# A change to a kernel

A Trainium2 kernel in raw Bass. Each change is traced through the code before it is run; then its result is given, and at the end why.

## The inputs

From the reference program:

~~~python
kernel_name = 'mk_gnn_ffn_d1_gnn_r8_1ee2d4'
~~~

The reference program's inputs, by name, type and shape:

~~~text
x: float32 [1250, 512]
src: int32 [41250]
dst: int32 [41250]
L0_gnn_wc: float32 [512, 512]
L0_gnn_wn: float32 [512, 512]
L0_gnn_bias: float32 [512]
L0_ffn_Wr: float32 [512, 8]
L0_ffn_br: float32 [8]
L0_ffn_W1: float32 [8, 512, 512]
L0_ffn_b1: float32 [8, 512]
L0_ffn_W2: float32 [8, 512, 512]
L0_ffn_b2: float32 [8, 512]
~~~

## The kernel

This version passes the check below. Parts that the changes do not touch are left out, as marked.

~~~python
import numpy as np
import concourse.bass as bass
from concourse import mybir
from contextlib import ExitStack
P = 128
H = 512
KC = H // P
N = 1250
E_EDGES = 41250
NEXP = 8
NT = -(-N // P)
LAST = N - (NT - 1) * P
NS = NT * P
ET = -(-E_EDGES // P)
TPC = 33
ETP = NT * TPC
GRP = 3
NG = TPC // GRP
SB = NT
MARGIN = 12
WIN = 28
WC = WIN * SB
QN = 32
QB = P // QN
QC = QN * SB
ROW = H + 2
TOKT = (N - NEXP) // P + NEXP
SLOTS = TOKT * P
PAD_SRC, PAD_DST = 16384, 8192
N_PAD_EDGES = ETP * P - E_EDGES
EPS = 1e-5
HB = NT // 2
TURN = 4
ROUNDS = -(-SB // TURN)
NPAY = 6
POOL_HOTS = 3
AHEAD = 4
ADJ_EXACT = 2048
ACT_TILES = [r for r in range(TPC) if (r + 1) * 20 // TPC > r * 20 // TPC]
ACT_TILES_0 = [r for r in range(TPC) if r % 8]
BASE = [P * r // TPC - MARGIN for r in range(TPC)]
def segments(r):
    out, d = [], BASE[r]
    while d < BASE[r] + WIN:
        c, q = d // P, d % P // QN
        end = min(BASE[r] + WIN, (d // QN + 1) * QN)
        out.append((c, q, (d - BASE[r]) * SB, (end - d) * SB, d % QN * SB))
        d = end
    return out
OPEN = {}
CLOSE = {}
for _r in range(TPC):
    for _c, _q, _, _, _ in segments(_r):
        OPEN.setdefault((_c, _q), _r)
        CLOSE[(_c, _q)] = _r
T_ID = 0
T_IOTA = T_ID + P
T_BASE = T_IOTA + WC // 2
T_EARLY = T_BASE + P
T_TRI = T_BASE + ETP
T_SMALL = T_TRI + P
T_PAD = T_SMALL + TOKT
T_PAY = T_PAD + NT
T_PLACE = T_PAY + NT * NPAY
T_DIFF = T_PLACE + NT * NEXP
T_TRI8 = T_DIFF + P
T_COLS = T_TRI8 + NEXP * NEXP
T_WIDE = HB * P
def tables():
    t = np.zeros((P, T_COLS + T_WIDE), np.float32)
    p = np.arange(P)
    t[:, T_ID:T_ID + P] = np.eye(P)
    t[:, T_TRI:T_TRI + P] = p[:, None] < p[None, :]
    t[:, T_IOTA:T_BASE] = np.arange(WC, dtype=np.float16).view(np.float32)
    t[:, T_SMALL:T_PAD] = np.arange(TOKT)
    t[:, T_BASE:T_BASE + ETP] = [SB * (P * i + b) for i in range(NT) for b in BASE]
    tok = P * np.arange(NT)[None, :] + p[:, None]
    t[:, T_PAD:T_PAD + NT] = tok >= N
    pay = np.zeros((P, NT, NPAY))
    pay[:, :, 0], pay[:, :, 1], pay[:, :, 2] = (tok - tok % P) * (tok < N), p[:, None] * (tok < N), tok < N
    t[:, T_PAY:T_PAY + NT * NPAY] = pay.reshape(P, -1)
    t[:, T_PLACE:T_DIFF] = (np.arange(NEXP) + NEXP - 1 + 8 * NEXP * (tok >= N)[:, :, None]).reshape(P, -1)
    d = np.eye(P) / 2 - np.eye(P, k=-1) / 2
    d[0, P - 1] = 0.5
    t[:, T_DIFF:T_DIFF + P] = d
    t[:, T_TRI8:T_COLS] = np.tril(np.ones((NEXP, NEXP)), -1).reshape(-1)
    t[:, T_COLS:] = np.arange(T_WIDE)
    return t
def wait_for(eng, sem, n):
    if not isinstance(n, int) or n > 0:
        eng.wait_ge(sem, n)
class Chain:
    def __init__(self, eng, sem, base=0):
        self.eng, self.sem, self.base, self.n = eng, sem, base, 0
    def link(self, ins):
        self.n += 1
        ins.then_inc(self.sem, 1)
        self.eng.wait_ge(self.sem, self.base + self.n)
def build(nc, x, src, dst, wc, wn, bias, Wr, br, W1, b1, W2, b2, tab, out):
    f32, bf16, f16, i32 = mybir.dt.float32, mybir.dt.bfloat16, mybir.dt.float16, mybir.dt.int32
    f32r = mybir.dt.float32r
    ALU, ACT, AX = mybir.AluOpType, mybir.ActivationFunctionType, mybir.AxisListType.X
    beta_rows = nc.dram_tensor("beta_rows", (NS, H), f32, kind="Internal").ap()
    node_rows = nc.dram_tensor("node_rows", (NS, ROW), f32, kind="Internal").ap()
    ctx = ExitStack()
    with ctx:
        def sb(name, shape, dt):
            return ctx.enter_context(nc.sbuf_tensor(name, shape, dt))
        def pb(name, shape, dt=f32):
            return ctx.enter_context(nc.psum_tensor(name, shape, dt))
        def sem(name):
            return ctx.enter_context(nc.semaphore(name))
        OH = P + WC
        with nc.sbuf_tensor("beta", [P, 2, NT, H], f32r) as beta:
            with nc.sbuf_tensor("ring", [P, TPC, OH], bf16) as ring:
                with nc.sbuf_tensor("lists", [P, 4 * ETP], f32) as lists:
# ... lines 117 to 121 left out
        with nc.sbuf_tensor("adj", [P, NT, NS], f16) as adj:
            with nc.sbuf_tensor("w_graph", [P, 2, KC, H], f32) as w_graph:
                pass
            with nc.sbuf_tensor("lhs", [P, 2, NT, P], f32r) as lhs:
# ... lines 126 to 137 left out
        X = xrow[:, :].rearrange("p (i c) -> p i c", i=NT)
# ... lines 139 to 158 left out
        onesb = sb("onesb", [P, P], bf16)
        onesf = sb("onesf", [P, P], f32)
        r0 = W1_LATE * KC * H
        raw = w1_sb[:, r0:r0 + 2 * 3 * P].bitcast(i32).rearrange("p (a c) -> p a c", a=2)
        rawf = w1_sb[:, r0 + 6 * P:r0 + 12 * P].rearrange("p (a c) -> p a c", a=2)
        lane_i = w1_sb[:, r0 + 12 * P:r0 + 15 * P].bitcast(i32)
        block_i = w1_sb[:, r0 + 16 * P:r0 + 19 * P].bitcast(i32)
# ... lines 166 to 190 left out
        def carve(n):
            used[0] += n
            assert used[0] <= NT * NS // 2 + 2 * KC * H
            return mid[:, used[0] - n:used[0]]
# ... lines 195 to 198 left out
        before = sb("before", [P, NEXP, NEXP], f32)
# ... lines 200 to 218 left out
        bankA = [pb(f"bankA{q}", [P, H]) for q in range(QB)]
# ... lines 220 to 235 left out
        S = {n: sem(n) for n in names}
# ... lines 237 to 240 left out
        def s(name):
            return S[name]
# ... lines 243 to 246 left out
        def _(sp):
            sp.dma_start(X[:, 0, 0:H], x[0:P, :]).then_inc(x_loaded[0], 16)
            def load_edges(c):
                for a, ids in enumerate((src, dst)):
                    sp.dma_start(raw[:, a, c * P:(c + 1) * P],
                                 ids[c * P * P:(c + 1) * P * P].rearrange("(t e) -> t e", e=P)).then_inc(edges_loaded[c], 16)
            def load_last_edges():
                full = (E_EDGES - 2 * P * P) // P
                at = (2 * P + full) * P
                sp.wait_ge(s("edge_pads_set"), 1)
                for a, ids in enumerate((src, dst)):
                    sp.dma_start(raw[0:full, a, 2 * P:3 * P],
                                 ids[2 * P * P:at].rearrange("(t e) -> t e", e=P)).then_inc(edges_loaded[2], 16)
                    sp.dma_start(raw[full:full + 1, a, 2 * P:2 * P + E_EDGES - at],
                                 ids[at:E_EDGES].rearrange("(t e) -> t e", t=1)).then_inc(edges_loaded[2], 16)
            load_edges(0)
            for c in range(KC):
# ... lines 264 to 277 left out
            def after_ring():
                for e in range(W1_LATE):
                    sp.dma_start(w1v[:, e], W1[e].rearrange("(k p) n -> p k n", p=P)).then_inc(s("w1_loaded"), 16)
                for e in range(W2_LATE, NEXP):
                    sp.dma_start(w2v[:, e], W2[e].rearrange("(k p) n -> p k n", p=P)).then_inc(s("w2_loaded"), 16)
            sp.wait_ge(s("flag_ready"), 1)
            slow = sp.value_load(flag_i[0:1, 0:1], min_val=0, max_val=1 << 30)
            def store_rows():
                with sp.Fori(0, NT) as i:
                    sp.wait_ge(s("x1_kept"), i + 1)
                    sp.wait_ge(s("rows_kept"), i + 1)
                    sp.dma_start(node_rows[bass.ds(i * P, P), :],
                                 X[:, bass.ds(i, 1), :].squeeze(1)).then_inc(s("rows_stored"), 16)
# ... lines 291 to 296 left out
                def store_beta(i):
                    sp.wait_ge(s("beta_whole"), i + 1)
                    sp.dma_start(beta_rows[bass.ds(i * P, P), :], whole_beta).then_inc(s("beta_stored"), 16)
# ... lines 300 to 305 left out
                if e == W2_LATE - 1:
                    sp.wait_ge(rows_got[AHEAD - 1], 16)
                sp.dma_start(w2v[:, e], W2[e].rearrange("(k p) n -> p k n", p=P)).then_inc(s("w2_loaded"), 16)
            sp.wait_ge(s("rows_stored"), 16 * NT)
            sp.dma_start(b2_b, b2.rearrange("e n -> (e n)").partition_broadcast(P)).then_inc(s("b2_loaded"), 16)
            sp.wait_ge(s("y_stored"), 16 * TOKT)
        @block.gpsimd
        def _(pool):
            pool.memset(eps[:, :], EPS).then_inc(s("consts_ready"), 1)
            pool.memset(raw[:, 0, 2 * P:3 * P], PAD_SRC)
            pool.memset(raw[:, 1, 2 * P:3 * P], PAD_DST).then_inc(s("edge_pads_set"), 1)
            pool.memset(onesb[:, :], 1.0)
            pool.memset(onesf[:, :], 1.0).then_inc(s("consts_ready"), 1)
            pool.wait_ge(s("wc_loaded"), 16)
            pool.dma_start(tabs[:, T_EARLY:T_COLS], tab[:, T_EARLY:T_COLS]).then_inc(s("more_tables"), 16)
            pool.dma_start(bias_b[:, :], bias.partition_broadcast(P)).then_inc(s("small_loaded"), 16)
            pool.dma_start(br_b[:, :], br.partition_broadcast(P)).then_inc(s("small_loaded"), 16)
            pool.dma_start(wr_sb[:, :, :], Wr.rearrange("(k p) n -> p k n", p=P)).then_inc(s("small_loaded"), 16)
            pool.dma_start(b1_rows[:, :], b1.rearrange("e (c p) -> (e c) p", p=P)).then_inc(s("small_loaded"), 16)
            def take_wait(took, col):
                pool.tensor_tensor(taker[:, col:col + 1], eps[:, :], eps[:, :], ALU.add).then_inc(took, 1)
            last_node, last_beta = pool.to_reg(N - 1), pool.to_reg(NS - 1)
            pool.wait_ge(s("small_loaded"), 64)
            with pool.Fori(0, NT) as i:
                pool.wait_ge(s("xn_ready"), i + 1)
                pool.tensor_tensor(X[:, bass.ds(i, 1), 0:H].squeeze(1), X[:, bass.ds(i, 1), 0:H].squeeze(1),
                                   bias_b[:, :], ALU.add).then_inc(s("bias_added"), 1)
            pool.wait_ge(s("flag_ready"), 1)
            slow = pool.value_load(flag_i[0:1, 0:1], min_val=0, max_val=1 << 30)
            with pool.If(slow == 0):
                pool.nop()
            with pool.Else():
                pool.wait_ge(s("beta_stored"), 16 * NT)
                pool.wait_ge(s("slow_lists"), 2)
                def gather(t, h):
                    wait_for(pool, s("edge_summed"), t + h * ETP)
                    pool.tensor_copy(gather_col[:, :], gather_at[:, bass.ds(t, 1)]).then_inc(s("col_ready"), 1)
                    wait_for(pool, s("took_slow"), t + h * ETP)
                    pool.wait_ge(s("col_ready"), t + (h * ETP + 1))
                    take_wait(s("took_slow"), 2)
                    pool.indirect_dma_start(got_row, None, beta_rows,
                                            bass.IndirectOffsetOnAxis(ap=gather_col[:, :], axis=0),
                                            bounds_check=last_beta, oob_is_err=False).then_inc(s("got_rows"), 16)
# ... lines 349 to 354 left out
            for i in range(POOL_HOTS):
                last = pool.tensor_scalar(lane_hot[:, i, :], iota16[:, 0:P], slot_lane_f[:, i:i + 1], None, ALU.is_equal)
            last.then_inc(s("lanes_ready"), 1)
            pool.wait_ge(s("rows_stored"), 16 * NT)
            pool.wait_ge(s("nodes_ready"), 1)
            for j in range(TOKT):
                pool.indirect_dma_start(rows[:, j, :], None, node_rows,
                                        bass.IndirectOffsetOnAxis(ap=node_i[:, j:j + 1], axis=0),
                                        bounds_check=last_beta, oob_is_err=False
                                        ).then_inc(rows_got[j] if j < AHEAD else s("later_rows"), 16)
            def store_result(j):
                wait_for(pool, s("took"), j)
                pool.wait_ge(s("y_ready"), j + 1)
                take_wait(s("took"), 1)
                pool.indirect_dma_start(out, bass.IndirectOffsetOnAxis(ap=row_at[:, :], axis=0), y_out, None,
                                        bounds_check=last_node, oob_is_err=False).then_inc(s("y_stored"), 16)
            store_result(0)
# ... lines 372 to 374 left out
        def _(act):
            def bank_evac(c, q):
                nc.scalar.activation(chunk[:, :, q * QN:(q + 1) * QN],
                                     bankA[q][:, 0:QC].rearrange("p (d s) -> p s d", s=SB), ACT.Copy,
                                     accum_out=bank_sums[:, bass.ds(c * QB + q, 1)]).then_inc(s("bank_out"), 1)
            def turned_evac(c, k):
                n = min(TURN, SB - k * TURN) * P
                act.wait_ge(s("turned"), c * ROUNDS + (k + 1))
                nc.scalar.copy(adj[:, bass.ds(c, 1), k * TURN * P:k * TURN * P + n].squeeze(1),
                               bankR[:, 0:n]).then_inc(s("turned_out"), 1)
            def widen(i, par, d0=0, d1=NT):
                nc.scalar.copy(lhs[:, par, d0:d1, :], adj[:, d0:d1, bass.ds(i * P, P)]).then_inc(s("lhs_ready"), 1)
            def stairs(i, g, first):
                if not first:
                    act.wait_ge(s("tiles_done"), i * NG + (g + 1 - NG))
                for r in range(g * GRP, (g + 1) * GRP):
                    if r in (ACT_TILES_0 if first else ACT_TILES):
                        last = nc.scalar.activation(ring[:, r, 0:P], iota16[:, 0:P], ACT.Sign, scale=-1.0,
                                                    bias=lane_half[:, bass.ds(i * TPC + r, 1)])
                last.then_inc(s("stairs_ready"), 1)
            def root(i):
                act.wait_ge(s("var_ready"), i + 1)
                nc.scalar.activation(std[:, :], mv[:, 1:2], ACT.Sqrt, bias=eps[:, 0:1]).then_inc(s("std_ready"), 1)
            def xT_copy(i):
                act.wait_ge(s("xT_turned"), i + 1)
                nc.scalar.copy(xT[:, :], bankT[:, :]).then_inc(s("xT_ready"), 1)
            act.dma_start(tabs[:, 0:T_EARLY], tab[:, 0:T_EARLY]).then_inc(s("tables_loaded"), 16)
            act.wait_ge(s("consts_ready"), 1)
            nc.scalar.activation(taker[:, 1:2], eps[:, 0:1], ACT.Sqrt)
            root(0)
            def lanes(c0, c1):
                act.wait_ge(s("edges_turned"), c1)
                nc.scalar.copy(lane_half[:, c0 * P:min(c1 * P, ETP)],
                               bankR[:, 0:min(c1 * P, ETP) - c0 * P]).then_inc(s("lanes_out"), 1)
            def body(i, first=False, final=False):
                def bank(q):
                    act.wait_ge(s("tiles_done"), i * NG + (CLOSE[(0, q)] // GRP + 1))
                    bank_evac(i, q)
                if first:
                    lanes(0, 1)
                    xT_copy(0)
                    act.wait_ge(s("lanes_out"), 1)
                    for g in range(4):
                        stairs(i, g, first)
                else:
                    if not final:
                        root(i + 1)
                    act.wait_ge(s("alpha_done"), i)
                    xT_copy(i)
                    act.wait_ge(s("tiles_done"), i * NG + (CLOSE[(-1, QB - 1)] // GRP + 1))
                    bank_evac(i - 1, QB - 1)
                    for g in range(2, 5):
                        stairs(i, g, first)
                    turned_evac(i - 1, 0)
                    stairs(i, 5, first)
                act.wait_ge(s("beta_done"), i + 1)
                nc.scalar.copy(beta[:, 0, bass.ds(i, 1), :].squeeze(1), bankB[:, :]).then_inc(s("beta_hi"), 1)
                if first:
                    lanes(1, 3)
                    stairs(i, 4, first)
                    stairs(i, 5, first)
                stairs(i, 6, first)
                if first:
                    root(1)
                if not first:
                    turned_evac(i - 1, 1)
                stairs(i, 7, first)
                stairs(i, 8, first)
                stairs(i, 9, first)
                stairs(i, 10, first)
                if not first:
                    turned_evac(i - 1, 2)
                if final:
                    act.wait_ge(s("alpha_done"), NT)
                    act.wait_ge(s("turned_out"), ROUNDS * (NT - 1))
                    widen(0, 0, 0, NT - 1)
                bank(0)
                bank(1)
                if first:
                    act.wait_ge(s("lanes_out"), 2)
                if not final:
                    stairs(i + 1, 0, False)
                    stairs(i + 1, 1, False)
                bank(2)
            body(0, True)
            with act.Fori(1, NT - 1) as i:
                body(i)
            body(NT - 1, final=True)
            act.wait_ge(s("tiles_done"), NT * NG)
            bank_evac(NT - 1, QB - 1)
            turned_evac(NT - 1, 0)
            act.wait_ge(s("turned_out"), ROUNDS * (NT - 1) + 1)
# ... lines 467 to 470 left out
            def second_norm(i):
                act.wait_ge(s("var2_ready"), i + 1)
                nc.scalar.activation(std2[:, :], mv2[:, 1:2], ACT.Sqrt, bias=eps[:, 0:1]).then_inc(s("std2_ready"), 1)
                nc.scalar.copy(X[:, bass.ds(i, 1), 0:H].squeeze(1), part[:, :]).then_inc(s("x1_kept"), 1)
                act.wait_ge(s("xn2_turned"), i + 1)
                wait_for(act, s("logits_done"), i)
                nc.scalar.copy(xT[:, :], bankT[:, :]).then_inc(s("xT2_ready"), 1)
            act.wait_ge(s("flag_ready"), 1)
            slow = act.value_load(flag_i[0:1, 0:1], min_val=0, max_val=1 << 30)
            with act.If(slow == 0):
                def block_out(i, par, final=False):
                    if not final:
                        act.wait_ge(s("sums_done"), i + 1)
                        widen(i + 2, par)
                    second_norm(i)
                block_out(0, 0)
                block_out(1, 1)
                with act.Fori(1, NT // 2 - 1) as m:
                    for par in range(2):
                        block_out(m * 2 + par, par)
                block_out(NT - 2, 0, final=True)
                block_out(NT - 1, 1, final=True)
            with act.Else():
                second_norm(0)
# ... lines 495 to 499 left out
            def xs_evac(j):
                act.wait_ge(s("xs_turned"), j + 1)
                nc.scalar.copy(xT[:, :], bankT[:, :]).then_inc(s("xs_out"), 1)
            def relu(j):
                act.wait_ge(s("h_turned"), j + 1)
                act.wait_ge(s("b1col_ready"), j + 1)
                for c in range(KC):
                    last = nc.scalar.activation(hidT[:, c * P:(c + 1) * P], bankC[:, c * P:(c + 1) * P], ACT.Relu,
                                                bias=b1_col[:, c:c + 1])
                last.then_inc(s("hT_ready"), 1)
# ... lines 510 to 515 left out
        def _(dve):
            V = nc.vector
            ch = Chain(dve, s("dve_pre"))
            V.memset(X[96:P, NT - 1, 0:H], 0.0).then_inc(s("pad_rows_zero"), 1)
            dve.wait_ge(x_loaded[0], 16)
            V.bn_stats(stats[:, :], X[:, 0, 0:H]).then_inc(s("stats_ready"), 1)
            dve.wait_ge(s("stats_ready"), 1)
            V.bn_aggr(mv[:, :], stats[:, :]).then_inc(s("var_ready"), 1)
            def edge_parts(c0, c1):
                for c in range(c0, c1):
                    dve.wait_ge(edges_loaded[c], 16 * (4 if c == 2 else 2))
                at = slice(c0 * P, c1 * P)
                V.tensor_scalar(lane_i[:, at], raw[:, 0, at], P - 1, None, ALU.bitwise_and)
                ch.link(V.tensor_scalar(block_i[:, at], raw[:, 0, at], 7, None, ALU.arith_shift_right))
                V.tensor_scalar(rawf[:, 0, at], lane_i[:, at], 0.5, None, ALU.add)
                V.scalar_tensor_tensor(rawf[:, 1, at], raw[:, 1, at], float(SB), block_i[:, at], ALU.mult,
                                       ALU.add).then_inc(s("edges_float"), 1)
            def keys(c0, c1):
                dve.wait_ge(s("edges_turned"), c1)
                end = min(c1 * P, ETP)
                if c0 == 0:
                    V.tensor_tensor(key[:, 0:P], bankC[:, 0:P], tabs[:, T_BASE:T_EARLY],
                                    ALU.subtract).then_inc(s("keys_out"), 1)
                else:
                    V.tensor_copy(key[:, P:ETP], bankC[:, 0:ETP - P]).then_inc(s("keys_out"), 1)
            def rest_of_tables():
                dve.wait_ge(s("more_tables"), 16)
                V.tensor_copy(trib[:, :], tabs[:, T_TRI:T_TRI + P])
                V.tensor_copy(pay[:, :, :], tabs[:, T_PAY:T_PAY + NT * NPAY].rearrange("p (i v) -> p i v", i=NT))
                V.tensor_copy(diff[:, :], tabs[:, T_DIFF:T_DIFF + P]).then_inc(s("casts_ready"), 1)
                V.tensor_tensor(key[:, P:ETP], key[:, P:ETP], tabs[:, T_EARLY:T_TRI],
                                ALU.subtract).then_inc(s("keys_out"), 1)
            edge_parts(0, 1)
            dve.wait_ge(s("std_ready"), 1)
            V.reciprocal(rstd[:, :], std[:, :]).then_inc(s("rstd_ready"), 1)
            dve.wait_ge(s("rstd_ready"), 1)
            V.tensor_scalar(xn[:, :], X[:, 0, 0:H], mv[:, 0:1], rstd[:, :], ALU.subtract,
                            ALU.mult).then_inc(s("xn_ready"), 1)
            dve.wait_ge(s("tables_loaded"), 16)
            keys(0, 1)
            dve.wait_ge(s("lanes_out"), 1)
            dve.wait_ge(s("keys_out"), 1)
            def add_alpha(i):
                dve.wait_ge(s("alpha_done"), i + 1)
                dve.wait_ge(s("bias_added"), i + 1)
                V.tensor_tensor(X[:, bass.ds(i, 1), 0:H].squeeze(1), X[:, bass.ds(i, 1), 0:H].squeeze(1),
                                bankC[:, :], ALU.add).then_inc(s("alpha_added"), 1)
            def body(i, first=False, second=False, final=False):
                on_act = ACT_TILES_0 if first else ACT_TILES
                late = 4 if first else 0
                if second:
                    dve.wait_ge(s("keys_out"), 2)
                    dve.wait_ge(s("lanes_out"), 2)
                for g in range(NG):
                    if not first:
                        dve.wait_ge(s("tiles_done"), i * NG + (g + 1 - NG))
                    if g == 1 + late and not final:
                        dve.wait_ge(s("stats_ready"), i + 2)
                        dve.wait_ge(s("xn_ready"), i + 1)
                    for r in range(g * GRP, (g + 1) * GRP):
                        if r not in on_act:
                            V.tensor_scalar(ring[:, r, 0:P], iota16[:, 0:P], lane_half[:, bass.ds(i * TPC + r, 1)], 0.5,
                                            ALU.is_le, ALU.subtract)
                        last = V.tensor_scalar(ring[:, r, P:OH], iota16[:, :], key[:, bass.ds(i * TPC + r, 1)],
                                               1.0 if r in on_act else 2.0, ALU.is_equal, ALU.mult)
                    last.then_inc(s("hot_ready"), 1)
                    if first and g == 3:
                        edge_parts(1, 3)
                    if first and g == 6:
                        keys(1, 3)
                    if second and g == 1:
                        rest_of_tables()
                    if g == late:
                        if first:
                            dve.wait_ge(x_loaded[1], 16)
                        if not final:
                            V.bn_stats(stats[:, :], X[:, bass.ds(i + 1, 1), 0:H].squeeze(1)).then_inc(s("stats_ready"), 1)
                    if g == 1 + late and not final:
                        V.bn_aggr(mv[:, :], stats[:, :]).then_inc(s("var_ready"), 1)
                    if g == 2 and not first:
                        add_alpha(i - 1)
                    if g == 3 + late and not final:
                        dve.wait_ge(s("std_ready"), i + 2)
                        V.reciprocal(rstd[:, :], std[:, :]).then_inc(s("rstd_ready"), 1)
                    if g == 4 + late and not final:
                        dve.wait_ge(s("rstd_ready"), i + 2)
                        dve.wait_ge(s("xT_turned"), i + 1)
                        V.tensor_scalar(xn[:, :], X[:, bass.ds(i + 1, 1), 0:H].squeeze(1), mv[:, 0:1], rstd[:, :],
                                        ALU.subtract, ALU.mult).then_inc(s("xn_ready"), 1)
                    if g == 7 and second:
                        dve.wait_ge(s("keys_out"), 3)
                        ch.link(V.tensor_scalar(missed, key, float(WC), None, ALU.is_ge))
                        ch.link(V.scalar_tensor_tensor(missed, key, 0.0, missed, ALU.is_lt, ALU.add))
                        V.tensor_reduce(checks[:, 0:1], missed, AX, ALU.add).then_inc(s("lists_checked"), 1)
                    if g == 9:
                        dve.wait_ge(s("beta_hi"), i + 1)
                        V.tensor_tensor(beta[:, 1, bass.ds(i, 1), :].squeeze(1), bankB[:, :],
                                        beta[:, 0, bass.ds(i, 1), :].squeeze(1), ALU.subtract).then_inc(s("beta_rest"), 1)
            body(0, first=True)
            dve.wait_ge(x_loaded[2], 16)
            body(1, second=True)
            for i in range(3, NT):
                dve.wait_ge(x_loaded[i], 16)
            with dve.Fori(2, NT - 1) as i:
                body(i)
            body(NT - 1, final=True)
            add_alpha(NT - 1)
            dve.wait_ge(s("bank_out"), NT * QB)
            ch.link(V.tensor_reduce(count[:, :], bank_sums[:, :], AX, ALU.max))
            V.tensor_scalar(checks[:, 1:2], count[:, :], float(ADJ_EXACT), None, ALU.is_ge).then_inc(s("sums_checked"), 1)
            dve.wait_ge(s("checks_summed"), 1)
            ch.link(V.tensor_reduce(flag_f[:, :], bankB[:, 0:2], AX, ALU.add))
            V.tensor_scalar(flag_i[:, :], flag_f[:, :], float(N_PAD_EDGES), None, ALU.subtract).then_inc(s("flag_ready"), 1)
            dve.wait_ge(s("b1_turned"), 1)
            V.tensor_copy(b1T[:, :], bankC[:, 0:NEXP * KC]).then_inc(s("b1_ready"), 1)
            def second_norm(i, ch):
                ch.link(V.bn_stats(stat2[:, :], part[:, :]))
                V.tensor_copy(taker[:, 0:1], stat2[:, 0:1])
                V.bn_aggr(mv2[:, 0:2], stat2[:, :]).then_inc(s("var2_ready"), 1)
                dve.wait_ge(s("std2_ready"), i + 1)
                ch.link(V.reciprocal(mv2[:, 1:2], std2[:, :]))
                wait_for(dve, s("xn2_turned"), i)
                V.tensor_scalar(xn[:, :], part[:, :], mv2[:, 0:1], mv2[:, 1:2], ALU.subtract, ALU.mult).then_inc(s("xn2_ready"), 1)
                V.tensor_copy(X[:, bass.ds(i, 1), H:H + 2].squeeze(1), mv2[:, :]).then_inc(s("rows_kept"), 1)
            dve.wait_ge(s("flag_ready"), 1)
            slow = dve.value_load(flag_i[0:1, 0:1], min_val=0, max_val=1 << 30)
            with dve.If(slow == 0):
                def graph_out(i, par):
                    c = Chain(dve, s("dve_fast"), i * 4)
                    Xi = X[:, bass.ds(i, 1), 0:H].squeeze(1)
                    dve.wait_ge(s("counts_done"), i + 1)
                    c.link(V.tensor_tensor(count[:, :], bankA[2 + par][:, 0:1], padding[:, bass.ds(i, 1)], ALU.add))
                    c.link(V.reciprocal(rcount[:, :], count[:, :]))
                    dve.wait_ge(s("sums_done"), i + 1)
                    wait_for(dve, s("x1_kept"), i)
                    V.scalar_tensor_tensor(part[:, :], bankA[par][:, :], rcount[:, 0:1], Xi, ALU.mult, ALU.add).then_inc(s("x1_ready"), 1)
                    dve.wait_ge(s("x1_ready"), i + 1)
                    second_norm(i, c)
                    assert c.n == 4
                graph_out(0, 0)
                graph_out(1, 1)
                with dve.Fori(1, NT // 2) as m:
                    for par in range(2):
                        graph_out(m * 2 + par, par)
            with dve.Else():
                dve.wait_ge(s("lhs_ready"), 3)
                def rejoin(i):
                    wait_for(dve, s("beta_stored"), i * 16)
                    V.tensor_tensor(whole_beta, beta[:, 0, bass.ds(i, 1), :].squeeze(1),
                                    beta[:, 1, bass.ds(i, 1), :].squeeze(1), ALU.add).then_inc(s("beta_whole"), 1)
# ... lines 666 to 675 left out
                c.link(V.tensor_tensor(block_f, block_f, src_rel, ALU.add))
                c.link(V.tensor_scalar(src_i, block_f, 0.5, None, ALU.subtract))
                V.tensor_scalar(gather_at, dst_f, float(NS - 1), None, ALU.min).then_inc(s("slow_lists"), 1)
                dve.wait_ge(s("wide_loaded"), 16)
                for h in range(2):
                    V.tensor_scalar(src_rel, src_i, float(h * T_WIDE), None, ALU.subtract).then_inc(s("slow_lists"), 1)
                    dve.wait_ge(s("slow_lists"), 2 + h)
                    def wide(t):
                        wait_for(dve, s("edge_summed"), t + h * ETP)
                        V.tensor_scalar(wide_hot, wide_iota, src_rel[:, bass.ds(t, 1)], None,
                                        ALU.is_equal).then_inc(s("wide_ready"), 1)
                    wide(0)
                    with dve.Fori(1, ETP) as t:
                        wide(t)
                    dve.wait_ge(s("edge_summed"), (h + 1) * ETP)
                    c = Chain(dve, s("dve_slow"), 2 * HB * h)
                    sums = [bankA[0], bankA[1], bankA[2], bankA[3], bankT]
                    for b in range(HB):
                        i = h * HB + b
                        c.link(V.tensor_tensor(count[:, :], bankB[:, b:b + 1], padding[:, i:i + 1], ALU.add))
                        c.link(V.reciprocal(rcount[:, :], count[:, :]))
                        V.scalar_tensor_tensor(X[:, i, 0:H], sums[b][:, :], rcount[:, 0:1], X[:, i, 0:H],
                                               ALU.mult, ALU.add).then_inc(s("slow_x1"), 1)
                dve.wait_ge(s("slow_x1"), NT)
                def block_norm(i):
                    wait_for(dve, s("x1_kept"), i)
                    wait_for(dve, s("xn2_ready"), i)
                    V.tensor_copy(part[:, :], X[:, bass.ds(i, 1), 0:H].squeeze(1)).then_inc(s("x1_ready"), 1)
                    dve.wait_ge(s("x1_ready"), i + 1)
                    second_norm(i, Chain(dve, s("dve_slow"), 4 * HB + i * 2))
                block_norm(0)
# ... lines 707 to 712 left out
            def over_exp(ap):
                return ap.unsqueeze(2).broadcast_to(full)
            def over_tiles(ap):
                return ap.unsqueeze(1).broadcast_to(full)
            logits = bankB[:, 0:NT * NEXP].rearrange("p (i e) -> p i e", e=NEXP)
            ch.link(V.tensor_tensor(logit[:, :, :], logits, over_tiles(br_b[:, :]), ALU.add))
# ... lines 719 to 729 left out
            ch.link(V.tensor_scalar(tiles_i[:, :], bankC[:, P:P + NEXP], P / 2 - 0.5, 1.0 / P, ALU.add, ALU.mult))
            ch.link(V.tensor_tensor(before[:, :, :], tri8, tiles_i[:, :].unsqueeze(1).broadcast_to([P, NEXP, NEXP]), ALU.mult))
            ch.link(V.tensor_reduce(first_slot[:, :], before[:, :, :], AX, ALU.add))
            ch.link(V.scalar_tensor_tensor(place[:, :, :], over_tiles(first_slot[:, :]), float(P),
# ... lines 734 to 746 left out
            def send(v):
                sh = [P, NT, NPAY // 2, TOKT]
                V.tensor_tensor(sent[:, :, v:v + NPAY // 2, :], tile_hot[:, :, :].unsqueeze(2).broadcast_to(sh),
                                pay[:, :, v:v + NPAY // 2].unsqueeze(3).broadcast_to(sh), ALU.mult).then_inc(s("sent_ready"), 1)
            send(0)
            dve.wait_ge(s("at_slots"), 1)
# ... lines 753 to 773 left out
            def xs_norm(j):
                wait_for(dve, s("xs_turned"), j)
                r = rows[:, bass.ds(j, 1), :].squeeze(1)
                V.tensor_scalar(xn[:, :], r[:, 0:H], r[:, H:H + 1], r[:, H + 1:H + 2], ALU.subtract,
                                ALU.mult).then_inc(s("xs_ready"), 1)
            def h_evac(j):
                dve.wait_ge(s("h_done"), j + 1)
                V.tensor_copy(hid, bankB[:, :]).then_inc(s("h_out"), 1)
                wait_for(dve, s("hT_ready"), j)
                V.tensor_copy(b1_col[:, :], b1_sel[:, bass.ds(j, 1), :].squeeze(1)).then_inc(s("b1col_ready"), 1)
            def add_b2(j):
                e = dve.value_load(exp_i[0:1, bass.ds(j, 1)], min_val=0, max_val=NEXP - 1)
                r = rows[:, bass.ds(j, 1), 0:H].squeeze(1)
                V.scalar_tensor_tensor(r, b2_b[:, bass.ds(e * H, H)], gate_s[:, bass.ds(j, 1)], r, ALU.mult,
                                       ALU.add).then_inc(s("b2_added"), 1)
            def result(j):
                dve.wait_ge(s("b2_added"), j + 1)
                dve.wait_ge(s("y_done"), j + 1)
                wait_for(dve, s("y_stored"), j * 16)
                r = rows[:, bass.ds(j, 1), :].squeeze(1)
                V.tensor_copy(row_at[:, :], out_i[:, bass.ds(j, 1)])
                V.scalar_tensor_tensor(y_out, bankA[0][:, :], gate_s[:, bass.ds(j, 1)], r[:, 0:H], ALU.mult,
                                       ALU.add).then_inc(s("y_ready"), 1)
            dve.wait_ge(rows_got[0], 16)
# ... lines 798 to 810 left out
            def step(j, first=False):
                xs_norm(j + 1)
                h_evac(j)
                if first:
                    dve.wait_ge(s("b2_loaded"), 16)
                add_b2(j - 1)
                result(j - 1)
# ... lines 818 to 822 left out
                step(j)
            h_evac(TOKT - 1)
            add_b2(TOKT - 2)
            add_b2(TOKT - 1)
            result(TOKT - 2)
            result(TOKT - 1)
        @block.tensor
        def _(pe):
            mm = nc.tensor.matmul
            def turn_edges(c0, c1):
                pe.wait_ge(s("edges_float"), 1 if c0 == 0 else 2)
                if c0:
                    pe.wait_ge(s("lanes_out"), 1)
                    pe.wait_ge(s("keys_out"), 1)
                for c in range(c0, c1):
                    nc.tensor.transpose(bankR[:, (c - c0) * P:(c - c0 + 1) * P], rawf[:, 0, c * P:(c + 1) * P], ident)
                    nc.tensor.transpose(bankC[:, (c - c0) * P:(c - c0 + 1) * P], rawf[:, 1, c * P:(c + 1) * P],
                                        ident).then_inc(s("edges_turned"), 1)
            def turn(c, k):
                pe.wait_ge(s("bank_out"), (c + 1) * QB)
                wait_for(pe, s("turned_out"), c * ROUNDS + k)
                for b in range(k * TURN, min((k + 1) * TURN, SB)):
                    at = (b - k * TURN) * P
                    last = mm(bankR[:, at:at + P], chunk[:, b, :], diff[:, :], start=True, stop=True)
                last.then_inc(s("turned"), 1)
            def tiles(i, g, first, final):
                pe.wait_ge(s("hot_ready"), i * NG + (g + 1))
                pe.wait_ge(s("stairs_ready"), i * NG + (g + 1))
                for r in range(g * GRP, (g + 1) * GRP):
                    for c, q, k0, n, col in segments(r):
                        if (c < 0 and first) or (c > 0 and final):
                            continue
                        start = OPEN[(c, q)] == r and c >= 0 and not (c == 0 and (1, q) in OPEN and not first)
                        if start:
                            if c == 1:
                                pe.wait_ge(s("bank_out"), i * QB + (q + 1))
                            elif not first:
                                pe.wait_ge(s("bank_out"), i * QB + (q + 1 - QB))
                        last = mm(bankA[q][:, col:col + n], ring[:, r, 0:P], ring[:, r, P + k0:P + k0 + n],
                                  start=start, stop=True, skip_group_check=True)
                last.then_inc(s("tiles_done"), 1)
            def body(i, first=False, second=False, final=False):
                if first:
                    pe.wait_ge(s("tables_loaded"), 16)
                    pe.wait_ge(s("consts_ready"), 2)
                    turn_edges(0, 1)
                pe.wait_ge(s("xn_ready"), i + 1)
                for c in range(KC):
                    last = nc.tensor.transpose(bankT[:, c * P:(c + 1) * P], xn[:, c * P:(c + 1) * P], ident)
                last.then_inc(s("xT_turned"), 1)
                tiles(i, 0, first, final)
                if not first:
                    tiles(i, 1, first, final)
                pe.wait_ge(s("xT_ready"), i + 1)
                if not first:
                    pe.wait_ge(s("beta_rest"), i)
                for c in range(KC):
                    if first:
                        pe.wait_ge(wn_loaded[c], 16)
                    last = mm(bankB[:, :], xT[:, c * P:(c + 1) * P], wn_sb[:, c, :], start=c == 0, stop=c == KC - 1)
                last.then_inc(s("beta_done"), 1)
                if not first:
                    if second:
                        pe.wait_ge(s("casts_ready"), 1)
                        pe.wait_ge(s("lanes_out"), 2)
                    turn(i - 1, 0)
                    tiles(i, 2, first, final)
                    tiles(i, 3, first, final)
                    tiles(i, 4, first, final)
                    turn(i - 1, 1)
                    pe.wait_ge(s("alpha_added"), i)
                else:
                    turn_edges(1, 3)
                    for g in range(1, 7):
                        tiles(i, g, first, final)
                    pe.wait_ge(s("wc_loaded"), 16)
                    pe.wait_ge(s("keys_out"), 2)
                for c in range(KC):
                    last = mm(bankC[:, :], xT[:, c * P:(c + 1) * P], wc_sb[:, c, :], start=c == 0, stop=c == KC - 1)
                last.then_inc(s("alpha_done"), 1)
                if not first:
                    turn(i - 1, 2)
                for g in range(7 if first else 5, NG):
                    tiles(i, g, first, final)
            body(0, first=True)
            body(1, second=True)
            with pe.Fori(2, NT - 1) as i:
                body(i)
            body(NT - 1, final=True)
            pe.wait_ge(s("alpha_added"), NT)
            pe.wait_ge(s("small_loaded"), 64)
            nc.tensor.transpose(bankC[:, 0:NEXP * KC], b1_rows[:, :], ident[0:NEXP * KC, 0:NEXP * KC]).then_inc(s("b1_turned"), 1)
            def partial(d, par=0):
                for a in range(2):
                    last = mm(bankA[par][:, :], lhs[:, par, d, :], beta[:, a, d, :], start=d == 0 and a == 0,
                              stop=True, skip_group_check=True)
                return last
            pe.wait_ge(s("lhs_ready"), 1)
            pe.wait_ge(s("bank_out"), NT * QB - QB + 1)
            partial(0)
            partial(1)
# ... lines 924 to 928 left out
            pe.wait_ge(s("beta_rest"), NT)
            mm(bankB[:, 0:2], onesf[:, :], checks[:, :], start=True, stop=True).then_inc(s("checks_summed"), 1)
            partial(5)
            partial(6)
# ... lines 933 to 936 left out
            def second_turn(i):
                pe.wait_ge(s("xn2_ready"), i + 1)
                for c in range(KC):
                    last = nc.tensor.transpose(bankT[:, c * P:(c + 1) * P], xn[:, c * P:(c + 1) * P], ident)
                last.then_inc(s("xn2_turned"), 1)
            def router(i):
                pe.wait_ge(s("xT2_ready"), i + 1)
                for c in range(KC):
                    last = mm(bankB[:, bass.ds(i * NEXP, NEXP)], xT[:, c * P:(c + 1) * P], wr_sb[:, c, :],
                              start=c == 0, stop=c == KC - 1)
                last.then_inc(s("logits_done"), 1)
# ... lines 948 to 950 left out
            with pe.If(slow == 0):
                def sums(i, par, first=False):
                    for d in range(NT):
                        last = mm(bankA[2 + par][:, 0:1], adj[:, d, bass.ds(i * P, P)], onesb[:, 0:1], start=d == 0,
                                  stop=d == NT - 1, skip_group_check=True)
                    last.then_inc(s("counts_done"), 1)
# ... lines 957 to 974 left out
                def edge(t, first=False):
                    pe.wait_ge(s("got_rows"), (t + 1) * 16)
                    pe.wait_ge(s("wide_ready"), t + 1)
                    for b in range(HB):
                        hot_b = wide_hot[:, b * P:(b + 1) * P]
                        mm(acc[b][:, :], hot_b, got_row, start=first, stop=True, skip_group_check=True)
                        last = mm(bankB[:, b:b + 1], hot_b, onesf[:, 0:1], start=first and b == 0, stop=True,
                                  skip_group_check=True)
                    last.then_inc(s("edge_summed"), 1)
# ... lines 984 to 996 left out
            W = NT * NEXP
# ... lines 998 to 1005 left out
            pe.wait_ge(s("lanes_ready"), 1)
            def to_slots(v, at, n):
                for i in range(NT):
                    last = mm(at, lane_hot[:, i, :], sent[:, i, v:v + n, :].rearrange("p v j -> p (v j)"),
                              start=i == 0 and v > 0, stop=True, skip_group_check=True)
                return last
# ... lines 1012 to 1014 left out
            def xs_turn(j):
                pe.wait_ge(s("xs_ready"), j + 1)
                for c in range(KC):
                    last = nc.tensor.transpose(bankT[:, c * P:(c + 1) * P], xn[:, c * P:(c + 1) * P], ident)
                last.then_inc(s("xs_turned"), 1)
            def expert_of(j):
                return pe.value_load(exp_i[0:1, bass.ds(j, 1)], min_val=0, max_val=NEXP - 1)
            def up(j):
                e = expert_of(j)
                pe.wait_ge(s("xs_out"), j + 1)
                for c in range(KC):
                    last = mm(bankB[:, :], xT[:, c * P:(c + 1) * P], w1_sb[:, bass.ds(e * (KC * H) + c * H, H)],
                              start=c == 0, stop=c == KC - 1)
                last.then_inc(s("h_done"), 1)
            def down(j):
                e = expert_of(j)
                pe.wait_ge(s("hT_ready"), j + 1)
                wait_for(pe, s("y_ready"), j)
                for c in range(KC):
                    last = mm(bankA[0][:, :], hidT[:, c * P:(c + 1) * P], w2_sb[:, bass.ds(e * (KC * H) + c * H, H)],
                              start=c == 0, stop=c == KC - 1)
                last.then_inc(s("y_done"), 1)
            def h_turn(j):
                pe.wait_ge(s("h_out"), j + 1)
                for c in range(KC):
                    last = nc.tensor.transpose(bankC[:, c * P:(c + 1) * P], hid[:, c * P:(c + 1) * P], ident)
                last.then_inc(s("h_turned"), 1)
# ... lines 1042 to 1063 left out
_INS = ['x', 'src', 'dst', 'L0_gnn_wc', 'L0_gnn_wn', 'L0_gnn_bias', 'L0_ffn_Wr', 'L0_ffn_br', 'L0_ffn_W1', 'L0_ffn_b1',
        'L0_ffn_W2', 'L0_ffn_b2']
def kernel(**inputs):
# ... lines 1067 to 1070 left out
    for name in _INS:
        a = np.ascontiguousarray(inputs[name])
        arrays[f"in_{name}"] = a
        args.append(nc.dram_tensor(f"in_{name}", a.shape, mybir.dt.from_np(a.dtype), kind="ExternalInput").ap())
    t = tables()
    arrays["tables"] = t
    args.append(nc.dram_tensor("tables", t.shape, mybir.dt.float32, kind="ExternalInput").ap())
    args.append(nc.dram_tensor("result", (N, H), mybir.dt.float32, kind="ExternalOutput").ap())
# ... lines 1079 to 1082 left out
~~~

## The check

Each version is built for the chip and then run in the instruction-level simulator with its race detector on. The run must end, and the outputs must be finite and agree with the reference within bounds. A version can fail by a data race, a semaphore race, a deadlock, NaN or inf, wrong values, a read of memory that it has not written, or a refusal by the build. The simulator fills memory that was never written with NaN and refuses most reads of bytes that still belong to an earlier tile.

## Change 1, to the kernel above

~~~diff
--- before.py
+++ after.py
@@ -92,10 +92,14 @@
 class Chain:
     def __init__(self, eng, sem, base=0):
         self.eng, self.sem, self.base, self.n = eng, sem, base, 0
-    def link(self, ins):
+    def mark(self, ins):
         self.n += 1
         ins.then_inc(self.sem, 1)
-        self.eng.wait_ge(self.sem, self.base + self.n)
+        return self.n
+    def need(self, n):
+        self.eng.wait_ge(self.sem, self.base + n)
+    def link(self, ins):
+        self.need(self.mark(ins))
 def build(nc, x, src, dst, wc, wn, bias, Wr, br, W1, b1, W2, b2, tab, out):
     f32, bf16, f16, i32 = mybir.dt.float32, mybir.dt.bfloat16, mybir.dt.float16, mybir.dt.int32
     f32r = mybir.dt.float32r
@@ -312,9 +316,9 @@
         @block.gpsimd
         def _(pool):
             pool.memset(eps[:, :], EPS).then_inc(s("consts_ready"), 1)
+            pool.memset(onesb[:, :], 1.0).then_inc(s("consts_ready"), 1)
             pool.memset(raw[:, 0, 2 * P:3 * P], PAD_SRC)
             pool.memset(raw[:, 1, 2 * P:3 * P], PAD_DST).then_inc(s("edge_pads_set"), 1)
-            pool.memset(onesb[:, :], 1.0)
             pool.memset(onesf[:, :], 1.0).then_inc(s("consts_ready"), 1)
             pool.wait_ge(s("wc_loaded"), 16)
             pool.dma_start(tabs[:, T_EARLY:T_COLS], tab[:, T_EARLY:T_COLS]).then_inc(s("more_tables"), 16)
@@ -326,8 +330,8 @@
                 pool.tensor_tensor(taker[:, col:col + 1], eps[:, :], eps[:, :], ALU.add).then_inc(took, 1)
             last_node, last_beta = pool.to_reg(N - 1), pool.to_reg(NS - 1)
             pool.wait_ge(s("small_loaded"), 64)
+            pool.wait_ge(s("alpha_added"), NT)
             with pool.Fori(0, NT) as i:
-                pool.wait_ge(s("xn_ready"), i + 1)
                 pool.tensor_tensor(X[:, bass.ds(i, 1), 0:H].squeeze(1), X[:, bass.ds(i, 1), 0:H].squeeze(1),
                                    bias_b[:, :], ALU.add).then_inc(s("bias_added"), 1)
             pool.wait_ge(s("flag_ready"), 1)
@@ -411,16 +415,17 @@
                     act.wait_ge(s("tiles_done"), i * NG + (CLOSE[(0, q)] // GRP + 1))
                     bank_evac(i, q)
                 if first:
+                    xT_copy(0)
                     lanes(0, 1)
-                    xT_copy(0)
                     act.wait_ge(s("lanes_out"), 1)
-                    for g in range(4):
+                    for g in range(7):
                         stairs(i, g, first)
+                    root(1)
                 else:
+                    act.wait_ge(s("alpha_done"), i)
+                    xT_copy(i)
                     if not final:
                         root(i + 1)
-                    act.wait_ge(s("alpha_done"), i)
-                    xT_copy(i)
                     act.wait_ge(s("tiles_done"), i * NG + (CLOSE[(-1, QB - 1)] // GRP + 1))
                     bank_evac(i - 1, QB - 1)
                     for g in range(2, 5):
@@ -431,11 +436,8 @@
                 nc.scalar.copy(beta[:, 0, bass.ds(i, 1), :].squeeze(1), bankB[:, :]).then_inc(s("beta_hi"), 1)
                 if first:
                     lanes(1, 3)
-                    stairs(i, 4, first)
-                    stairs(i, 5, first)
-                stairs(i, 6, first)
-                if first:
-                    root(1)
+                else:
+                    stairs(i, 6, first)
                 if not first:
                     turned_evac(i - 1, 1)
                 stairs(i, 7, first)
@@ -526,7 +528,10 @@
                     dve.wait_ge(edges_loaded[c], 16 * (4 if c == 2 else 2))
                 at = slice(c0 * P, c1 * P)
                 V.tensor_scalar(lane_i[:, at], raw[:, 0, at], P - 1, None, ALU.bitwise_and)
-                ch.link(V.tensor_scalar(block_i[:, at], raw[:, 0, at], 7, None, ALU.arith_shift_right))
+                return ch.mark(V.tensor_scalar(block_i[:, at], raw[:, 0, at], 7, None, ALU.arith_shift_right))
+            def edge_floats(c0, c1, parts):
+                ch.need(parts)
+                at = slice(c0 * P, c1 * P)
                 V.tensor_scalar(rawf[:, 0, at], lane_i[:, at], 0.5, None, ALU.add)
                 V.scalar_tensor_tensor(rawf[:, 1, at], raw[:, 1, at], float(SB), block_i[:, at], ALU.mult,
                                        ALU.add).then_inc(s("edges_float"), 1)
@@ -545,19 +550,19 @@
                 V.tensor_copy(diff[:, :], tabs[:, T_DIFF:T_DIFF + P]).then_inc(s("casts_ready"), 1)
                 V.tensor_tensor(key[:, P:ETP], key[:, P:ETP], tabs[:, T_EARLY:T_TRI],
                                 ALU.subtract).then_inc(s("keys_out"), 1)
-            edge_parts(0, 1)
+            parts = edge_parts(0, 1)
             dve.wait_ge(s("std_ready"), 1)
             V.reciprocal(rstd[:, :], std[:, :]).then_inc(s("rstd_ready"), 1)
             dve.wait_ge(s("rstd_ready"), 1)
             V.tensor_scalar(xn[:, :], X[:, 0, 0:H], mv[:, 0:1], rstd[:, :], ALU.subtract,
                             ALU.mult).then_inc(s("xn_ready"), 1)
+            edge_floats(0, 1, parts)
             dve.wait_ge(s("tables_loaded"), 16)
             keys(0, 1)
             dve.wait_ge(s("lanes_out"), 1)
             dve.wait_ge(s("keys_out"), 1)
             def add_alpha(i):
                 dve.wait_ge(s("alpha_done"), i + 1)
-                dve.wait_ge(s("bias_added"), i + 1)
                 V.tensor_tensor(X[:, bass.ds(i, 1), 0:H].squeeze(1), X[:, bass.ds(i, 1), 0:H].squeeze(1),
                                 bankC[:, :], ALU.add).then_inc(s("alpha_added"), 1)
             def body(i, first=False, second=False, final=False):
@@ -580,10 +585,10 @@
                                                1.0 if r in on_act else 2.0, ALU.is_equal, ALU.mult)
                     last.then_inc(s("hot_ready"), 1)
                     if first and g == 3:
-                        edge_parts(1, 3)
-                    if first and g == 6:
+                        edge_floats(1, 3, edge_parts(1, 3))
+                    if first and g == 9:
                         keys(1, 3)
-                    if second and g == 1:
+                    if second and g == 5:
                         rest_of_tables()
                     if g == late:
                         if first:
@@ -648,6 +653,7 @@
                     c.link(V.reciprocal(rcount[:, :], count[:, :]))
                     dve.wait_ge(s("sums_done"), i + 1)
                     wait_for(dve, s("x1_kept"), i)
+                    dve.wait_ge(s("bias_added"), i + 1)
                     V.scalar_tensor_tensor(part[:, :], bankA[par][:, :], rcount[:, 0:1], Xi, ALU.mult, ALU.add).then_inc(s("x1_ready"), 1)
                     dve.wait_ge(s("x1_ready"), i + 1)
                     second_norm(i, c)
@@ -694,6 +700,7 @@
                         i = h * HB + b
                         c.link(V.tensor_tensor(count[:, :], bankB[:, b:b + 1], padding[:, i:i + 1], ALU.add))
                         c.link(V.reciprocal(rcount[:, :], count[:, :]))
+                        dve.wait_ge(s("bias_added"), i + 1)
                         V.scalar_tensor_tensor(X[:, i, 0:H], sums[b][:, :], rcount[:, 0:1], X[:, i, 0:H],
                                                ALU.mult, ALU.add).then_inc(s("slow_x1"), 1)
                 dve.wait_ge(s("slow_x1"), NT)
@@ -829,6 +836,10 @@
         @block.tensor
         def _(pe):
             mm = nc.tensor.matmul
+            def warm(n):
+                for _ in range(n):
+                    mm(bankA[QB - 1][:, :], onesb[:, :], onesb[:, :].unsqueeze(1).broadcast_to([P, H // P, P]),
+                       start=True, stop=True)
             def turn_edges(c0, c1):
                 pe.wait_ge(s("edges_float"), 1 if c0 == 0 else 2)
                 if c0:
@@ -863,15 +874,18 @@
                 last.then_inc(s("tiles_done"), 1)
             def body(i, first=False, second=False, final=False):
                 if first:
+                    pe.wait_ge(s("consts_ready"), 2)
+                    warm(12)
                     pe.wait_ge(s("tables_loaded"), 16)
-                    pe.wait_ge(s("consts_ready"), 2)
-                    turn_edges(0, 1)
                 pe.wait_ge(s("xn_ready"), i + 1)
                 for c in range(KC):
                     last = nc.tensor.transpose(bankT[:, c * P:(c + 1) * P], xn[:, c * P:(c + 1) * P], ident)
                 last.then_inc(s("xT_turned"), 1)
-                tiles(i, 0, first, final)
-                if not first:
+                if first:
+                    turn_edges(0, 1)
+                    warm(2)
+                else:
+                    tiles(i, 0, first, final)
                     tiles(i, 1, first, final)
                 pe.wait_ge(s("xT_ready"), i + 1)
                 if not first:
@@ -893,7 +907,7 @@
                     pe.wait_ge(s("alpha_added"), i)
                 else:
                     turn_edges(1, 3)
-                    for g in range(1, 7):
+                    for g in range(7):
                         tiles(i, g, first, final)
                     pe.wait_ge(s("wc_loaded"), 16)
                     pe.wait_ge(s("keys_out"), 2)
~~~

### Trace

1. The diff, in order.
- `Chain.link` splits into `mark` and `need`; semaphore `dve_pre`.
- Pool: the `onesb` memset moves second and increments `consts_ready`, which now totals 3. The `onesf` memset stays last.
- Pool: the bias loop waits `alpha_added` >= NT once, instead of `xn_ready` per trip.
- ACT: `xT_copy(0)` goes before `lanes(0, 1)`. First-body stairs 0..6 and `root(1)` come before the `beta_done` wait. In other bodies `root(i + 1)` follows `xT_copy(i)`.
- DVE: `edge_parts` splits, with `edge_floats(0, 1)` after the first `xn`. `keys(1, 3)` moves to g 9 and `rest_of_tables` to g 5.
- DVE: `add_alpha` loses its `bias_added` wait. Both x1 paths gain one.
- PE: `warm` writes `bankA[3]`. `turn_edges(0, 1)` follows the xT transposes. `tiles(0, 0)` follows `turn_edges(1, 3)`.

2. Chain. `edge_parts(0, 1)` marks n=1, and `ch.need(1)` precedes the `rawf` writes. `edge_parts(1, 3)` marks 2 and needs 2. The mark sits on `block_i`; `lane_i` is the earlier instruction on a FIFO queue. Later links continue at 3 with base 0. The counts agree.

3. `warm` operands. The stationary is bf16 [128,128] in SBUF. The moving operand is [128,4,128] with step 0 in a middle dim, so 512 columns. The output is 512 fp32, exactly one bank. Partitions still come from dim 0, so it is legal. `onesb` is covered by `consts_ready` >= 2, which now means the eps and onesb memsets.

4. Does `warm` pollute `bankA[3]`? The last warm precedes the tiles on PE. For c=0, q=3, first body, `start = OPEN[(c, q)] == r and c >= 0 and not (... and not first)` is true. That clears the bits of the whole bank in all four quadrants, so later columns overwrite rather than add. The Trainium skill (PSUM page) states that `first_mm` clears the whole bank. Data of 128 left there is not accumulated.

5. First-body progress. DVE: parts, std_ready 1, xn_ready 1, edge_floats (edges_float 1), then keys(0,1) waits edges_turned 1. PE: warm 12, tables, xn_ready 1, xT_turned 1, edges_float 1, edges_turned 1, warm 2, xT_ready 1. ACT: xT_copy, lanes, stairs 0..6. No engine waits on a later one.

6. `root(1)` needs var_ready 2. DVE reaches it at g 5, which needs stats_ready 2 and xn_ready 1, with no tiles wait in the first body. DVE g 7 waits std_ready 2, set by ACT before its `beta_done` wait. g 8 needs xT_turned 1. g 9 runs `keys(1, 3)` after edges_turned 3. PE reaches that after edges_float 2 from g 3, with lanes_out 1 and keys_out 1. Then beta_hi 1 comes from ACT after beta_done 1. PE runs tiles 0..6 on stairs_ready 7 and hot_ready 7, then waits keys_out 2, which g 9 gives. No cycle.

7. Is bankC or bankR overwritten too soon? PE waits `keys_out` 2 before the alpha matmul into bankC. `turn(0, 0)` writes bankR after `lanes_out` 2. Closed.

8. Second body. At g 5 DVE needs tiles_done 6, reached in body 0. g 3 needs std_ready 3: ACT has alpha_done 1, then xT_turned 2, then var_ready 3 from g 1. PE turned xT after xn_ready 2. g 5 gives casts_ready, which PE awaits after its beta matmul; that matmul needs beta_rest 1, from body 0. Keys of bodies 1 and 2 lie in columns 33..98; the rewrite covers 128 up, and the g 7 wait on `keys_out` 3 precedes body 3 (99..131). Closed.

9. Middle body, i=5. ACT waits alpha_done 5, xT_turned 6, then var_ready 7. DVE gives var_ready 7 at g 1 of body 5 after tiles_done 46, which is group 1 of body 4. DVE g 3 waits std_ready 7. PE needs xn_ready 6 from DVE body 4. Progress holds. In the last body, i=9, `root` is absent under `final`.

10. Bias. Pool writes X only after alpha_added 10, when the DVE reads in bn_stats, xn and add_alpha are all older on the FIFO. Trip 0 gives bias_added 1, trip 9 gives 10. `graph_out(i)` waits i+1 before reading Xi, and the slow path likewise for i 0..9. Pool awaits nothing that those reads produce. X is ordered.

11. `onesf`. Who orders its memset before PE reads it? Before the change, PE's `pe.wait_ge(s("consts_ready"), 2)` needed the increment on `onesf`. Now values run eps 1, onesb 2, onesf 3, and PE still waits 2. PE reads it at `mm(bankB[:, 0:2], onesf[:, :], checks[:, :], ...)`, where only `beta_rest` is waited in the printed lines nearby.

12. Can another chain cover it? `edge_pads_set` precedes onesf. `bias_added` once passed through DVE's `add_alpha` to PE; that wait is removed, and it now comes only after `flag_ready`, which follows this matmul. `lanes_ready` is later too. ACT waits `consts_ready` only for 1.

13. What remains is `more_tables` and `small_loaded` 64, increments of DMAs that Pool issues after the memset. PE waits `small_loaded` 64 before `b1_turned`. Those increments report the DMAs' own data. The kernel itself puts a `col_ready` wait between a Pool `tensor_copy` and a Pool indirect DMA, so issue is not treated as completion of earlier Pool work. The Trainium skill (GPSIMD page) says completion gates whatever waits on the instruction's semaphore and does not hold back the next Pool instruction. So no printed wait orders the memset's completion before PE's read. Parts of this stretch of PE's code (two gaps) are left out; no wait is assumed there.

14. In time the memset lands long before the read, so values would be right. Wrong values or NaN are unlikely; an unordered write/read pair is what a race detector reports.

15. Weighing: deadlocks, bank reuse, key columns and the X ordering close. The remaining fault is the `onesf` memset, whose increment is number 3 while PE waits for 2, leaving only DMA issue order as cover. The forecast is a reported data race on `onesf`, with doubt over whether the detector counts Pool's DMA issue as following the memset.

Verdict before the run: it fails with a data race (chance of passing: 41 in 100).

### Result

The version failed with a data race.

~~~text
RaceCondition: Single-core race (core 0)
READ(onesf) without proper synchronization with prior op WRITE(onesf) which is Pool instruction #9, but this READ is only synchronized with Pool instructions through #8.
Prior Instruction I-191 :  PL Memset out=[dt.float32@onesf_set:[[128, 128], [1, 128]]] mode=Const constant=1065353216  update:S[consts_ready]++1
Current Instruction I-2739 :  PE Matmult wait:S[beta_rest]>=10 out=[dt.float32@bankB_set:[[512, 128], [1, 2]]] in=[dt.float32@checks_set:[[2, 128], [1, 2]], dt.float32@onesf_set:[[128, 128], [1, 128]]] start_tensor_calc=True stop_tensor_calc=True tile_size=(128, 128) tile_position=(0, 0)  update:S[checks_summed]++1
~~~

## Trying a fix

Step 11 found it: Pool instruction #9, memset I-191 on `onesf`, carries the third `consts_ready` increment, while PE waits only for 2. Matmult I-2739 therefore knows Pool through #8; its own `beta_rest` >= 10 wait adds no ordering with #9. A PE wait for 3 must precede it.

~~~diff
--- before.py
+++ after.py
@@ -877,4 +877,5 @@
                     pe.wait_ge(s("consts_ready"), 2)
                     warm(12)
+                    pe.wait_ge(s("consts_ready"), 3)
                     pe.wait_ge(s("tables_loaded"), 16)
                 pe.wait_ge(s("xn_ready"), i + 1)
~~~

`consts_ready` totals exactly 3, so the new wait ends and orders the `onesf` memset before every later PE read, including those of `edge`. `warm(12)` still starts at 2. Pool needs nothing from PE before its third increment, so no deadlock arises. The remaining risk is a second fault hidden by the first, in the moved bias, keys or tables or in lines left out; the printed chains for these close. Chance of passing: 88 in 100.

The patched version passed the check.

The run confirms that waiting for `consts_ready` 3 removes the race and that this wait ends; the patched version was not run on a chip. The patch cures the fault. One link before the patch was put wrongly: PE's wait for 2 reaches only the `onesb` memset, and the order through #8, the second edge-pad memset, comes by way of `edge_pads_set`, SP's last edge loads, `edges_loaded[2]` and DVE's `edges_float`. `warm(12)` may still start at 2, but PE's first transposes now also wait for the two edge-pad memsets and the `onesf` memset, which they do not read. The wait could instead stand directly before the `checks` matmul, which would spare the transposes that extra order. The single run does not test the change's other hunks one by one.

## Why change 1 failed

A wait for a count protects only the writes whose increments are needed to reach it and what is ordered before those increments. The message names the one Pool memset that PE's waits leave out. Before the change `consts_ready` had two increments, on the `eps` and `onesf` memsets, so PE's wait for 2 covered `onesf`.

The Trainium skill's GPSIMD page says that completion gates what waits on the instruction's semaphore.

The trace in hindsight. The forecast was right, and for the real cause. Step 11 decided it by recounting `consts_ready` and naming the very matmul in the message.

Step 15 left one doubt, whether the detector takes Pool's DMA issue, behind `small_loaded` 64, as following the memset. The message settles that for the checker. Step 13 assumed no wait in the left-out PE lines, and the message shows they hold no cover. Step 14's timing statement is an estimate that no run shows. The patched version's pass supports, in the simulator, the closing of the deadlock, bank, key and X-order questions in steps 4 to 10.

To carry over. When an increment is added or moved on a counting semaphore, recount which instruction each existing wait value now covers, and check every buffer that the old value protected, including one read far later on the waiting engine. A wait on a later DMA from the same Pool queue did not count as cover for an earlier memset.
